# A change to a kernel

A Trainium2 kernel in raw Bass. Each change is traced through the code before it is run; then its result is given, and at the end why.

## The inputs

From the reference program:

~~~python
kernel_name = 'mk_gnn_resnorm_d1_gnn_r64_60270e'
_drawn_inputs = setup_inputs
def setup_inputs(seed: int=0):
    np.random.seed(seed)
    _w = jnp.asarray
    def _rec_inputs():
        import jax
        import jax.numpy as jnp
        _gk = jax.random.key(seed)
        x = -0.000202 + 1 * jax.random.normal(jax.random.fold_in(_gk, 1), (50000, 128), jnp.float32)
        src = jax.random.randint(jax.random.fold_in(_gk, 2), (12500,), 0, 50000, jnp.int32)
        dst = jnp.minimum((50000 * jax.random.uniform(jax.random.fold_in(_gk, 3), (12500,)) ** 2.0).astype(jnp.int32), 49999)
        _o = jnp.argsort(dst, stable=True)
        src = src[_o]
        dst = dst[_o]
        edge_attr_128 = -5.16925e-05 + 1.00005 * jax.random.normal(jax.random.fold_in(_gk, 11), (12500, 128), jnp.float32)
        return (x, src, dst, edge_attr_128)
    x, src, dst, edge_attr_128 = _rec_inputs()
    def _L0_gnn_setup():
        import jax, jax.numpy as jnp
        import numpy as np
        N_NODES = 50000
        N_EDGES = 12500
        X_DIM = 128
        HID = 128
        IN_CH = X_DIM + HID
        OUT_CH = 128
        key = jax.random.key(seed)
        ks = jax.random.split(key, 10)
        x = jax.random.normal(ks[0], (N_NODES, X_DIM), dtype=jnp.float32)
        edge_index = jax.random.randint(ks[1], (2, N_EDGES), 0, N_NODES, dtype=jnp.int64)
        edge_attr = jax.random.normal(ks[2], (N_EDGES, HID), dtype=jnp.float32)
        def lin(k, fan_in, fan_out):
            k1, k2 = jax.random.split(k)
            bound = 1.0 / np.sqrt(fan_in)
            W = jax.random.uniform(k1, (fan_in, fan_out), minval=-bound, maxval=bound, dtype=jnp.float32)
            b = jax.random.uniform(k2, (fan_out,), minval=-bound, maxval=bound, dtype=jnp.float32)
            return (W, b)
        W0, b0 = lin(ks[3], IN_CH, HID)
        W2, b2 = lin(ks[4], HID, HID)
        W3, b3 = lin(ks[5], HID, OUT_CH)
        return {'x': x, 'edge_index': edge_index, 'edge_attr': edge_attr, 'W0': W0, 'b0': b0, 'W2': W2, 'b2': b2, 'W3': W3, 'b3': b3}
    _L0_gnn_all = _L0_gnn_setup()
    _L0_gnn_in = {k: v for k, v in _L0_gnn_all.items() if k in ('W0', 'b0', 'W2', 'b2', 'W3', 'b3')}
    del _L0_gnn_all
    return {'x': x, 'src': src, 'dst': dst, 'edge_attr_128': edge_attr_128, 'L0_gnn_W0': _L0_gnn_in['W0'], 'L0_gnn_b0': _L0_gnn_in['b0'], 'L0_gnn_W2': _L0_gnn_in['W2'], 'L0_gnn_b2': _L0_gnn_in['b2'], 'L0_gnn_W3': _L0_gnn_in['W3'], 'L0_gnn_b3': _L0_gnn_in['b3']}
def setup_inputs(seed=0):
    import zlib
    import numpy as np
    out = dict(_drawn_inputs(seed))
    spreads = {}
    factors = {'L0_gnn_b0': 5.114}
    for name, (base, spread) in spreads.items():
        noise = np.random.default_rng([zlib.crc32(name.encode()), seed]).standard_normal(out[name].shape)
        drawn = base * np.exp(spread * noise) if base else spread * noise
        out[name] = jnp.asarray(drawn.astype(out[name].dtype))
    for name, factor in factors.items():
        out[name] = (out[name] * factor).astype(out[name].dtype)
    return out
~~~

## The kernel

This version passes the check below. Parts that the changes do not touch are left out, as marked.

~~~python
from contextlib import ExitStack
import concourse.bass as bass
from concourse import mybir
ALU = mybir.AluOpType
ACT = mybir.ActivationFunctionType
AX_X = mybir.AxisListType.X
F32 = mybir.dt.float32
BF16 = mybir.dt.bfloat16
I32 = mybir.dt.int32
P = 128
J = 4
EPS = 1e-5
SKIP = 65536.0
ID_BITS = 14
KEY_MASK = 65535
SIGN = 31
TOP = 2 ** 30
PAD = 2.0 ** 127
def gnn_resnorm(nc, x, src, attr, W0, b0, W2, b2, W3, b3, x_items, pairs, word_rows, key_rows, out):
    N, F = x.shape
    E = src.shape[0]
    EP = 125
    EC = E // EP
    assert F == P and E == EP * EC and EC % J == 0 and EC <= P
    assert N <= KEY_MASK and N < SKIP and E <= 2 ** ID_BITS and E < P * P
    ROWS = J * P
    COLS = J * EP
    ND = -(-N // ROWS)
    NE = EC // J
    WORD_ROWS = -(-E // P)
    ROW_BITS = 9
    assert ROWS == 1 << ROW_BITS
    SLOTS = 4
    SUM_SLOTS = 3
    AHEAD = 3
    Z = 3
    H = 3
    X = 7
    ROOT_SLOTS = 2
    DENSE_BETWEEN = 2
    ITEMS = [("dense", d) for d in range(ND - DENSE_BETWEEN * (NE - 1))]
    for g in range(NE):
        ITEMS.append(("edge", g))
        if g < NE - 1:
            ITEMS += [("dense", len(ITEMS) - g - 1 + n) for n in range(DENSE_BETWEEN)]
    LAST = len(ITEMS)
    ITEMS.append(("last", 0))
    NI = len(ITEMS)
    DENSE_AT = [c for c in range(NI) if ITEMS[c][0] == "dense"]
    EDGE_AT = [c for c in range(NI) if ITEMS[c][0] == "edge"]
    assert [ITEMS[c][1] for c in DENSE_AT] == list(range(ND)) and [ITEMS[c][1] for c in EDGE_AT] == list(range(NE))
    ALONE = 6
    ROOTS = [(c, c + 1) for c in range(0, NI - ALONE, 2)] + [(c,) for c in range(NI - ALONE, NI)]
    ROOT_OF = [r for r in range(len(ROOTS)) for c in ROOTS[r]]
    assert [c for items in ROOTS for c in items] == list(range(NI))
    LOG = 7
    def distances(k, low, high):
        return [1 << b for b in reversed(range(k)) if low <= b < high]
    first = sum(([("flip", k - 1, 0)] * (k > 1) + [("compare", k, d) for d in distances(k, 0, LOG)]
                 for k in range(1, LOG + 1)), [])
    GROUP = 4
    GROUPS = [first[n:n + GROUP] for n in range(0, len(first), GROUP)]
    TURNED = []
    for k in range(LOG + 1, 2 * LOG + 1):
        for run_of in ([("flip", k - 1, 0)] + [("compare", k, d >> LOG) for d in distances(k, LOG, 2 * LOG)],
                       [("take", k, 0)] + [("compare", k, d) for d in distances(k, 0, LOG)]):
            TURNED.append(len(GROUPS))
            half = len(run_of) if len(run_of) <= GROUP else -(-len(run_of) // 2)
            GROUPS += [run_of[n:n + half] for n in range(0, len(run_of), half)]
    DONE = [1]
    for group in GROUPS:
        DONE.append(DONE[-1] + len(group))
    NET_AT = [1]
    for group in GROUPS:
        NET_AT.append((NET_AT[-1] + len(group)) % 2)
    OUT_STEP = [c + 7 if len(ROOTS[ROOT_OF[c]]) == 2 else c + 6 for c in range(NI)]
    SORT_AT = 1
    KEY_AT = SORT_AT + len(GROUPS)
    TURN_AT = KEY_AT + 3
    SHIFT_AT = KEY_AT
    MASK_LEAD = 3
    PAIR_X = {2 + 3 * g // 2: g for g in range(NE)}
    PAIR_ATTR = {2 + g: g for g in range(NE)}
    SUM_LEAD = 2
    SUM_AT = [EDGE_AT[g] - SUM_LEAD - (g == NE - 1) for g in range(NE)]
    SUMS = {SUM_AT[g]: g for g in range(NE)}
    END_AT = SUM_AT[-1] + 1
    STEPS_END = NI + 7
    FUSED_FROM = 8
    FUSED_TO = TURN_AT + 6
    WARM_UP = 6
    PROMPT = min(d for d in range(ND) if OUT_STEP[DENSE_AT[d]] > DENSE_AT[ND - 1 - AHEAD])
    assert max(PAIR_X) + 4 < min(SUMS) and TURN_AT + 4 < min(SUMS) - MASK_LEAD
    assert SUM_AT[-1] > EDGE_AT[-2] - 1 and END_AT + 2 == EDGE_AT[-1] and EDGE_AT[-1] + 1 == LAST
    with ExitStack() as ctx:
        def sb(name, shape, dt=F32):
            return ctx.enter_context(nc.sbuf_tensor(name, shape, dt))
        def psum(name):
            return ctx.enter_context(nc.psum_tensor(name, [P, J * P], F32))
        def sem(name):
            return ctx.enter_context(nc.semaphore(name))
        side_ps = psum("side_ps")
        l1_ps = [psum(f"l1_ps{k}") for k in range(2)]
        l2_ps = [psum(f"l2_ps{k}") for k in range(2)]
        z_ps = [psum(f"z_ps{k}") for k in range(Z)]
# ... lines 106 to 114 left out
        bias_x = sb("bias_x", [P, 1])
        bias1 = sb("bias1", [P, 1])
        neg_b0 = sb("neg_b0", [P, 1])
        b0_plus = sb("b0_plus", [P, 1])
# ... lines 119 to 164 left out
        same = sb("same", [P, 2 * J, EP])
# ... lines 166 to 183 left out
        xT = sb("xT", [P, X, J * P])
        e1 = sb("e1", [P, 2, J * P])
        e2 = sb("e2", [P, 2, J * P])
        h1 = sb("h1", [P, H, J * P])
        h2 = sb("h2", [P, H, J * P])
        sq = sb("sq", [P, 2, J, P])
# ... lines 190 to 206 left out
        bias_x_ready = sem("bias_x_ready")
        parts_split = sem("parts_split")
        bias_rows_ready = sem("bias_rows_ready")
        neg_b0_ready = sem("neg_b0_ready")
        below_ready = sem("below_ready")
        net_done = sem("net_done")
        net_turned = sem("net_turned")
        keyA_ready = sem("keyA_ready")
        keys_stored = sem("keys_stored")
        key_ready = sem("key_ready")
        edge_ready = sem("edge_ready")
        words_stored = sem("words_stored")
        words_loaded = sem("words_loaded")
        words_turned = sem("words_turned")
        key_mm = sem("key_mm")
        target_known = sem("target_known")
        target_turned = sem("target_turned")
        target_ready = sem("target_ready")
        ends_ready = sem("ends_ready")
        same_ready = sem("same_ready")
        same_free = sem("same_free")
        sum_ready = sem("sum_ready")
        parts_ready = sem("parts_ready")
        last_ready = sem("last_ready")
        last_turned = sem("last_turned")
        last_sum_ready = sem("last_sum_ready")
        end_sum_mm = sem("end_sum_mm")
        end_sum_ready = sem("end_sum_ready")
        x_end_loaded = sem("x_end_loaded")
        turn_ready = sem("turn_ready")
        xT_ready = sem("xT_ready")
        edge_xT_ready = sem("edge_xT_ready")
        l1_ready = sem("l1_ready")
        exp1_ready = sem("exp1_ready")
        min1_ready = sem("min1_ready")
        h1_ready = sem("h1_ready")
        l2_ready = sem("l2_ready")
        exp2_ready = sem("exp2_ready")
        min2_ready = sem("min2_ready")
        h2_ready = sem("h2_ready")
        z_ready = sem("z_ready")
        z_seeded = sem("z_seeded")
        means_ready = sem("means_ready")
        shift_split = sem("shift_split")
        shift_turned = sem("shift_turned")
        shift_ready = sem("shift_ready")
        shift_spread = sem("shift_spread")
        above1_ready = sem("above1_ready")
        above2_ready = sem("above2_ready")
        ssq_ready = sem("ssq_ready")
        log_ready = sem("log_ready")
        seed_ready = sem("seed_ready")
        newton_step = sem("newton_step")
        rstd_ready = sem("rstd_ready")
        o_ready = sem("o_ready")
        keyB_loaded = [sem(f"keyB_loaded{k}") for k in range(SLOTS)]
        x_fetched = [sem(f"x_fetched{k}") for k in range(SLOTS)]
        x_paired = [sem(f"x_paired{k}") for k in range(SLOTS)]
        attr_paired = sem("attr_paired")
        pair_got = [sem(f"pair_got{k}") for k in range(SLOTS)]
        dense_out = sem("dense_out")
        x_loaded = [sem(f"x_loaded{k}") for k in range(SLOTS)]
        stored = [sem(f"stored{k}") for k in range(SLOTS)]
        scattered = sem("scattered")
        scatter_on = sem("scatter_on")
        def at_least(eng, semaphore, value):
            if value > 0:
                eng.wait_ge(semaphore, value)
        def got(g):
            return 16 * J * (g // SLOTS + 1)
        def is_dense(c):
            return ITEMS[c][0] == "dense"
        def item_in(c):
            return 0 <= c < NI
        def is_edge(c):
            return ITEMS[c][0] == "edge"
        def blocks(c):
            return 1 if c == LAST else J
        def rows(c):
            return P if is_dense(c) else EC if c == LAST else EP
        def cols(c):
            return blocks(c) * rows(c)
        def root_cols(r):
            return (P, 2 * J) if len(ROOTS[r]) == 2 else (rows(ROOTS[r][0]), blocks(ROOTS[r][0]))
        def root_at(c):
            return J * ROOTS[ROOT_OF[c]].index(c)
        def fused(s):
            return FUSED_FROM <= s < KEY_AT and s % 2 == 0 or KEY_AT <= s < FUSED_TO
        def spared(s):
            return s < KEY_AT and not fused(s)
        def below_count(c):
            return sum(spared(n + 1) for n in range(c + 1))
        def run(parts, beside):
            beside = list(beside)
            for part in parts:
                part()
                if beside:
                    beside.pop(0)()
            for part in beside:
                part()
        block = ctx.enter_context(nc.Block())
        @block.sync
        def _(sp):
# ... lines 310 to 313 left out
            def rows_of(ap, d):
                first = N - ROWS if d == ND - 1 else d * ROWS
                return ap[first:first + ROWS, :].rearrange("(p j) f -> p (j f)", p=P)
            def load(d):
                if d >= SLOTS:
                    sp.wait_ge(xT_ready, d - SLOTS + 1)
                sp.dma_start(x_sb[:, d % SLOTS, :], x_items[d * P:(d + 1) * P, :]).then_inc(x_loaded[d % SLOTS], 16)
            def store(d):
                sp.wait_ge(o_ready, DENSE_AT[d] + 1)
                if d == ND - 1:
                    sp.wait_ge(stored[(d - 1) % SLOTS], 16 * ((d - 1) // SLOTS + 1))
                sp.dma_start(rows_of(out, d), o_sb[:, d % SLOTS, :]).then_inc(stored[d % SLOTS], 16)
            def confirm(d):
                sp.wait_ge(stored[d % SLOTS], 16 * (d // SLOTS + 1))
                sp.sem_inc(dense_out, 1)
                confirmed[0] = d
            confirmed = [-1]
            def pair_x(g):
                k = g % SLOTS
                sp.wait_ge(x_fetched[k], 16 * J * (g // SLOTS + 1))
                sp.dma_start(pairs.rearrange("(p c) f -> p c f", p=EP)[:, J * g:J * g + J, 0:P],
                             x_early[0:EP, k, :, :]).then_inc(x_paired[k], 16)
            def pair_attr(g):
                last = min(E, ROWS * (g + 1))
                sp.dma_start(pairs[ROWS * g:last, P:2 * P], attr[ROWS * g:last, :]).then_inc(attr_paired, 16)
            def load_keys(g):
                k = g % SLOTS
                at_least(sp, same_ready, J * (g - SLOTS + 1))
                sp.dma_start(keyB[:, k, :],
                             key_rows[g * COLS:g * COLS + COLS].rearrange("(a e) -> a e", a=1).to_broadcast([P, COLS]))\
                    .then_inc(keyB_loaded[k], 16)
# ... lines 345 to 347 left out
            for c in range(STEPS_END):
# ... lines 349 to 351 left out
                if c == KEY_AT + 1:
                    sp.wait_ge(words_stored, 16)
                    sp.dma_start(words[0:EC, :], word_rows[0:E].rearrange("(c e) -> c e", e=EP)).then_inc(words_loaded, 16)
                if item_in(c) and is_dense(c) and ITEMS[c][1] + AHEAD < ND:
                    load(ITEMS[c][1] + AHEAD)
                if item_in(c - 7) and is_dense(c - 7):
                    d = ITEMS[c - 7][1]
                    store(d)
                    if d >= PROMPT:
# ... lines 361 to 366 left out
                if c in PAIR_X:
                    pair_x(PAIR_X[c])
                if c == TURN_AT + 1:
                    sp.wait_ge(keyA_ready, 1)
                    sp.dma_start(key_rows.rearrange("(c e) -> c e", e=EP), keyA[0:EC, :]).then_inc(keys_stored, 16)
                if c == TURN_AT + 3:
                    sp.wait_ge(keys_stored, 16)
                    for g in range(SLOTS):
                        load_keys(g)
                if c in SUMS and SUMS[c] + SLOTS < NE:
                    load_keys(SUMS[c] + SLOTS)
        @block.gpsimd
        def _(pool):
# ... lines 380 to 385 left out
            def fetch_x(g):
                k = g % SLOTS
                at_least(pool, x_paired[k], 16 * (g // SLOTS))
                for j in range(J):
                    nc.gpsimd.indirect_dma_start(
                        out=x_early[0:EP, k, j, :], out_offset=None, in_=x[:, :],
                        in_offset=bass.IndirectOffsetOnAxis(ap=src_i[0:EP, J * g + j:J * g + j + 1], axis=0),
                    ).then_inc(x_fetched[k], 16)
# ... lines 394 to 402 left out
            def may_scatter(c):
                need = pool.value_load(dense_need[0:1, c:c + 1], min_val=1, max_val=ND)
                pool.wait_ge(dense_out, need)
                pool.sem_inc(scatter_on, 1)
            def scatter_out(g):
                pool.wait_ge(o_ready, EDGE_AT[g] + 1)
                for c in range(J * g, J * g + J):
                    if g >= NE - 2:
                        may_scatter(c)
                    elif c == J * g:
# ... lines 413 to 417 left out
            pool.wait_ge(src_loaded, 16)
            for g in range(NE):
                fetch_x(g)
            for k in range(SLOTS):
                pool.wait_ge(x_paired[k], 16 * len(range(k, NE, SLOTS)))
            pool.wait_ge(attr_paired, 16 * NE)
            pool.wait_ge(edge_ready, 1)
            for g in range(NE):
                gather(g)
            pool.wait_ge(ends_ready, 1)
# ... lines 428 to 431 left out
            pool.wait_ge(target_ready, 1)
            for g in range(NE):
                scatter_out(g)
            pool.wait_ge(dense_out, ND)
            pool.wait_ge(o_ready, LAST + 1)
            nc.gpsimd.indirect_dma_start(
# ... lines 438 to 442 left out
        def _(pe):
            T = nc.tensor
            def warm_up():
                pe.wait_ge(zeros_made, 1)
                for k in range(WARM_UP):
                    T.matmul(z_ps[2][:, 0:P], zeros[:], zeros[:], start=True, stop=True)
            def bias2_product():
                pe.wait_ge(w2_loaded, 16)
                T.matmul(z_ps[0][:, 0:1], w2[:], minus_one[:], start=True, stop=True).then_inc(setup_mm, 1)
            def bias_x_products():
                pe.wait_ge(b_loaded, 16 * 3)
                pe.wait_ge(w3c_ready, 1)
                T.matmul(z_ps[1][:, 0:1], center[:], b_in[:, 2:3], start=True, stop=False)
                T.matmul(z_ps[1][:, 0:1], w3c[:], minus_one[:], start=False, stop=True).then_inc(setup_mm, 1)
            def bias1_product():
                pe.wait_ge(bias_x_ready, 1)
                T.matmul(z_ps[2][:, 0:1], w0x[:], bias_x[:], start=True, stop=True)
            def turn_b0():
                pe.wait_ge(parts_split, 1)
                T.transpose(z_ps[2][0:3, P:2 * P], bias_parts[:], ident[:]).then_inc(setup_mm, 1)
            def turn_net(n):
                pe.wait_ge(net_done, DONE[TURNED[n]])
                T.transpose(side_ps[:, (n % 2) * P:(n % 2 + 1) * P], net[:, NET_AT[TURNED[n]], :], ident[:])\
                    .then_inc(net_turned, 1)
            def turn_words():
                pe.wait_ge(words_loaded, 16)
                T.transpose(side_ps[0:EP, P:P + EC], words[0:EC, :], ident[0:EC, 0:EC]).then_inc(words_turned, 1)
            def row_keys():
                pe.wait_ge(keyA_ready, 2)
                T.matmul(side_ps[0:EC, 3 * P:3 * P + 1], next_row[0:EC, 0:EC], end_next[0:EC, :], start=True, stop=True)
                pe.wait_ge(key_ready, 1)
                T.matmul(side_ps[:, 0:EC], first_row[0:EP, :], key[0:EP, :], start=True, stop=True)
                T.matmul(side_ps[:, P:P + EC], last_row[0:EP, :], key[0:EP, :], start=True, stop=True).then_inc(key_mm, 1)
            def turn_target():
                pe.wait_ge(target_known, 1)
                pe.wait_ge(ends_ready, 1)
                T.transpose(side_ps[0:EP, 2 * P:2 * P + EC], target[0:EC, :], ident[0:EC, 0:EC]).then_inc(target_turned, 1)
            def turn_shift():
                pe.wait_ge(shift_split, 1)
                pe.wait_ge(target_ready, 1)
                T.transpose(side_ps[0:3, 0:P], shift_parts[:], ident[:]).then_inc(shift_turned, 1)
            def spread_shift():
                pe.wait_ge(shift_ready, 1)
                T.matmul(side_ps[0:EP, P:2 * P], ones_row[0:3, 0:EP], shift_rows[0:3, :], start=True, stop=True)\
                    .then_inc(shift_spread, 1)
            def sums(g):
                def some(half):
                    def do():
                        if half == 0:
                            pe.wait_ge(pair_got[g % SLOTS], got(g))
                            at_least(pe, sum_ready, g)
                        for j in range(2 * half, 2 * half + 2):
                            c = J * g + j
                            pe.wait_ge(same_ready, c + 1)
                            T.matmul(side_ps[:, j * EP:(j + 1) * EP], pair_edge[0:EP, c, P:2 * P], same[0:EP, c % (2 * J), :],
                                     start=True, stop=True).then_inc(same_free, 1)
                    return do
                if g == 0:
                    pe.wait_ge(target_ready, 1)
                    pe.wait_ge(shift_ready, 2)
                else:
                    pe.wait_ge(edge_xT_ready, g)
                return [some(0), some(1)]
            def turn_last():
                pe.wait_ge(last_ready, 1)
                T.transpose(side_ps[0:EC, 0:P], lastT[:], ident[:]).then_inc(last_turned, 1)
            def end_sums():
                pe.wait_ge(edge_xT_ready, NE)
                T.matmul(side_ps[:, P:P + EC], last_sum[0:EC, :], end_mask[0:EC, :], start=True, stop=True)\
                    .then_inc(end_sum_mm, 1)
            def add_bias(ps, n, done):
                T.matmul(ps, bias_rows[0:3, :], ones_row[0:3, 0:n], start=False, stop=True).then_inc(done, 1)
            def layer1(s, c):
                n = cols(c)
                d = ITEMS[c][1]
                if is_dense(c):
                    pe.wait_ge(x_loaded[d % SLOTS], 16 * (d // SLOTS + 1))
                    x_in = x_sb[:, d % SLOTS, :]
                else:
                    pe.wait_ge(edge_xT_ready, NE + 1 if c == LAST else d + 1)
                    x_in = xT[:, c % X, 0:n]
                at_least(pe, h1_ready, c - 1)
                ps = l1_ps[c % 2][:, 0:n]
                alone = is_dense(c) and not fused(s)
                mm = T.matmul(ps, w0x[:], x_in, start=True, stop=alone)
                if alone:
# ... lines 529 to 534 left out
                else:
                    g = ITEMS[c][1]
                    pe.wait_ge(sum_ready, g + 1)
                    T.matmul(ps, w0e[:], sumT[:, g % SUM_SLOTS, 0:n], start=False, stop=True).then_inc(l1_ready, 1)
            def turn(c):
# ... lines 540 to 542 left out
                else:
                    pe.wait_ge(pair_got[ITEMS[c][1] % SLOTS], got(ITEMS[c][1]))
                if c == LAST:
                    pe.wait_ge(end_sum_ready, 1)
                elif c == EDGE_AT[-1]:
                    pe.wait_ge(last_sum_ready, 1)
                else:
                    pe.wait_ge(sum_ready, ITEMS[c][1] + 1)
                for j in range(blocks(c)):
                    rows_in = x_end[0:q, :] if c == LAST else pair_edge[0:q, J * ITEMS[c][1] + j, 0:P]
                    mm = T.transpose(side_ps[:, j * q:(j + 1) * q], rows_in, ident[0:q, 0:q])
                mm.then_inc(turn_ready, 1)
            def layer2(c):
                n = cols(c)
                pe.wait_ge(h1_ready, c + 1)
                at_least(pe, h2_ready, c - 1)
                T.matmul(l2_ps[c % 2][:, 0:n], w2[:], h1[:, c % H, 0:n], start=True, stop=True).then_inc(l2_ready, 1)
            def layer3(c):
                q = rows(c)
                pe.wait_ge(h2_ready, c + 1)
                if is_dense(c):
                    pe.wait_ge(xT_ready, ITEMS[c][1] + 1)
                at_least(pe, o_ready, c - Z + 1)
                if ITEMS[c][0] == "edge":
                    pe.wait_ge(z_seeded, ITEMS[c][1] + 1)
                for j in range(blocks(c)):
                    z = z_ps[c % Z][0:q, j * P:(j + 1) * P]
                    if ITEMS[c][0] != "edge":
                        T.matmul(z, xT[:, c % X, j * q:(j + 1) * q], center[:], start=j == 0, stop=False, skip_group_check=True)
                    mm = T.matmul(z, h2[:, c % H, j * q:(j + 1) * q], w3c[:], start=False, stop=True, skip_group_check=True)
                mm.then_inc(z_ready, 1)
            warm_up()
            pe.wait_ge(w0x_loaded, 16)
            for c in range(STEPS_END):
                if c == 7:
                    pe.wait_ge(consts_made, 5)
                    pe.wait_ge(bias_rows_ready, 1)
                if c == EDGE_AT[0]:
                    pe.wait_ge(w0e_loaded, 16)
                parts = []
                if item_in(c - 1):
                    parts.append(lambda: layer1(c, c - 1))
                if item_in(c + 1) and not is_dense(c + 1):
                    parts.append(lambda: turn(c + 1))
                if item_in(c - 3):
                    parts.append(lambda: layer2(c - 3))
                if item_in(c - 5):
                    parts.append(lambda: layer3(c - 5))
                beside = []
                if c == 1:
                    beside = [bias2_product]
                elif c == 2:
                    beside = [bias_x_products, lambda: None, bias1_product]
                elif c == 5:
                    beside = [lambda: None, turn_b0]
                elif c - SORT_AT in TURNED:
                    beside = [lambda: None, lambda: None, lambda: turn_net(TURNED.index(c - SORT_AT))]
                elif c == TURN_AT:
                    beside = [lambda: None, lambda: None, turn_words]
                elif c == TURN_AT + 1:
                    beside = [lambda: None, lambda: None, row_keys]
                elif c == TURN_AT + 3:
                    beside = [lambda: None, lambda: None, turn_target]
                elif c == TURN_AT + 4:
                    beside = [lambda: None, lambda: None, turn_shift]
                elif c == TURN_AT + 5:
                    beside = [lambda: None, lambda: None, spread_shift]
                elif c in SUMS:
                    beside = sums(SUMS[c])
                elif c == END_AT:
                    beside = [lambda: None, turn_last]
                elif c == EDGE_AT[-1] - 1:
                    beside = [lambda: None, lambda: None, lambda: None, end_sums]
                run(parts, beside)
        @block.scalar
        def _(act):
            A = nc.scalar
            def copy_sums(g):
                n = COLS
                act.wait_ge(same_free, J * (g + 1))
                at_least(act, l1_ready, EDGE_AT[g - SUM_SLOTS] + 1 if g >= SUM_SLOTS else 0)
                at_least(act, parts_ready, g - SUM_SLOTS + 1)
                A.copy(sumT[:, g % SUM_SLOTS, 0:n], side_ps[:, 0:n]).then_inc(sum_ready, 1)
            def turned(c):
                n = cols(c)
                if is_dense(c):
                    d = ITEMS[c][1]
                    act.wait_ge(x_loaded[d % SLOTS], 16 * (d // SLOTS + 1))
                    if c == 0:
                        act.wait_ge(bias_x_ready, 1)
                    turned_x = x_sb[:, d % SLOTS, :]
                else:
                    act.wait_ge(turn_ready, NE + 1 if c == LAST else ITEMS[c][1] + 1)
                    turned_x = side_ps[:, 0:n]
                A.activation(xT[:, c % X, 0:n], turned_x, ACT.Identity, bias=bias_x[:, 0:1])\
                    .then_inc(xT_ready if is_dense(c) else edge_xT_ready, 1)
            def exp(c, ps, ready, bias, e, done):
                n = cols(c)
                act.wait_ge(ready, c + 1)
                A.activation(e[:, c % 2, 0:n], ps[:, 0:n], ACT.Exp, bias=bias[:, 0:1]).then_inc(done, 1)
            def below(c, ps):
                act.wait_ge(l1_ready, c + 1)
                A.activation(e1[:, c % 2, :], ps[:, :], ACT.Relu, bias=neg_b0[:, 0:1], scale=-1.0).then_inc(below_ready, 1)
            def exp_below(c):
                act.wait_ge(below_ready, below_count(c))
                A.activation(e1[:, c % 2, :], e1[:, c % 2, :], ACT.Exp, scale=-1.0).then_inc(exp1_ready, 1)
            def above(c, ps, used, bias, h, done):
                n = cols(c)
                act.wait_ge(used, c - H + 1)
                A.activation(h[:, c % H, 0:n], ps[:, 0:n], ACT.Relu, bias=bias[:, 0:1]).then_inc(done, 1)
            def squares(c):
                q = rows(c)
                b = blocks(c)
                r = ROOT_OF[c]
                at = root_at(c)
                act.wait_ge(z_ready, c + 1)
                if len(ROOTS[r]) == 1:
                    act.wait_ge(rstd_ready, r - ROOT_SLOTS + 1)
                for j in range(b):
                    t = A.activation(sq[0:q, c % 2, j, :], z_ps[c % Z][0:q, j * P:(j + 1) * P], ACT.Square,
                                     scale=float(P) ** -0.5, accum_out=ssq[0:q, r % ROOT_SLOTS, at + j:at + j + 1])
                t.then_inc(ssq_ready, 1)
                if c == ROOTS[r][-1]:
                    q, n = root_cols(r)
                    y = seed[0:q, r % ROOT_SLOTS, 0:n]
                    act.wait_ge(ssq_ready, c + 1)
                    A.activation(y, ssq[0:q, r % ROOT_SLOTS, 0:n], ACT.Ln, bias=eps[0:q, 0:1]).then_inc(log_ready, 1)
                    act.wait_ge(log_ready, r + 1)
                    A.activation(y, y, ACT.Exp, scale=-0.5).then_inc(seed_ready, 1)
            act.dma_start(x_sb[:, 0, :], x_items[0:P, :]).then_inc(x_loaded[0], 16)
            act.dma_start(w2[:], W2[:, :]).then_inc(w2_loaded, 16)
            act.dma_start(w3[:], W3[:, :]).then_inc(w3_loaded, 16)
            A.preload_act_table_set("natural_log_exp_and_others")
            act.wait_ge(b_loaded, 16 * 3)
            for c in range(STEPS_END):
                if c == 2:
                    act.wait_ge(bias2_ready, 1)
                if c == 1:
                    act.wait_ge(neg_b0_ready, 1)
                if c == EDGE_AT[0] + 1:
                    act.wait_ge(bias_rows_ready, 1)
                parts = []
                if item_in(c - 1):
                    bias = bias1 if not is_dense(c - 1) else minus_one if fused(c) else b_in
                    if spared(c):
                        parts.append(lambda: below(c - 1, l1_ps[(c - 1) % 2]))
                    else:
                        parts.append(lambda: exp(c - 1, l1_ps[(c - 1) % 2], l1_ready, bias, e1, exp1_ready))
                    if is_edge(c - 1):
                        parts.append(lambda: above(c - 1, l1_ps[(c - 1) % 2], l2_ready, bias1, h1, above1_ready))
                copies = [] if c == 1 else [0, 1] if c == 2 else [c - 1] if item_in(c - 1) and is_dense(c - 1) else []
                if item_in(c + 1) and not is_dense(c + 1):
                    copies.append(c + 1)
                for n in copies:
                    parts.append(lambda n=n: turned(n))
                if item_in(c - 1) and spared(c):
                    parts.append(lambda: exp_below(c - 1))
                if item_in(c - 3):
                    parts.append(lambda: exp(c - 3, l2_ps[(c - 3) % 2], l2_ready, bias2, e2, exp2_ready))
                    if is_edge(c - 3):
                        parts.append(lambda: above(c - 3, l2_ps[(c - 3) % 2], z_ready, bias2, h2, above2_ready))
                if c in SUMS:
                    parts.append(lambda: copy_sums(SUMS[c]))
                if item_in(c - 5):
                    parts.append(lambda: squares(c - 5))
                run(parts, [])
        @block.vector
        def _(dve):
            chain = [0]
            def link(ins):
                chain[0] += 1
                ins.then_inc(dve_chain, 1)
                dve.wait_ge(dve_chain, chain[0])
            V = nc.vector
            def constants():
                V.memset(zeros[:], 0.0)
                V.memset(minus_one[:], -1.0).then_inc(zeros_made, 1)
                V.memset(eps[:], EPS)
                V.memset(ssq[:], 1.0)
                V.memset(net[:, 0, :], PAD)
                dve.wait_ge(consts_made, 2)
                V.tensor_copy(prow_f[:], prow_i[:])
                link(V.tensor_copy(diff[:], diff_i[:]))
                V.tensor_scalar(ident[:], diff[:], 0.0, None, ALU.is_equal)
                link(V.tensor_scalar(center[:], diff[:], 0.0, -1.0 / P, ALU.is_equal, ALU.add))
            def row_constants():
                V.memset(dup[:], 0.0)
                V.tensor_scalar(next_row[:], diff[:], 1.0, None, ALU.is_equal)
                V.tensor_scalar(first_row[:], zeros[:], prow_f[:, 0:1], 0.0, ALU.add, ALU.is_equal)
                V.tensor_scalar(last_row[:], zeros[:], prow_f[:, 0:1], float(EP - 1), ALU.add, ALU.is_equal)
            def center_w3():
                dve.wait_ge(w3_loaded, 16)
                link(V.reduce_sum(w3_sum[:], w3[:], AX_X))
                link(V.tensor_scalar(w3_mean[:], w3_sum[:], 1.0 / P, None, ALU.mult))
                V.tensor_scalar(w3c[:], w3[:], w3_mean[:, 0:1], None, ALU.subtract).then_inc(w3c_ready, 1)
            def make_neg_b0():
                dve.wait_ge(b_loaded, 16 * 3)
                V.tensor_scalar(neg_b0[:], b_in[:, 0:1], -1.0, None, ALU.mult).then_inc(neg_b0_ready, 1)
                V.tensor_scalar(b0_plus[:], b_in[:, 0:1], 1.0, None, ALU.add)
                link(V.tensor_scalar(bias_rest[:], b_in[:, 0:1], 1.0, None, ALU.add))
            def make_bias2():
                dve.wait_ge(setup_mm, 1)
                link(V.tensor_scalar(bias2[:], z_ps[0][:, 0:1], b_in[:, 1:2], None, ALU.add))
                V.tensor_scalar(neg_bias2[:], bias2[:], -1.0, None, ALU.mult).then_inc(bias2_ready, 1)
            def make_bias_x():
                dve.wait_ge(setup_mm, 2)
                V.tensor_copy(bias_x[:], z_ps[1][:, 0:1]).then_inc(bias_x_ready, 1)
            def split_b0(part):
                link(V.tensor_copy(bias_low[:], bias_rest[:]))
                if part < 2:
                    link(V.tensor_copy(bias_parts[:, part:part + 1], bias_low[:]))
                    link(V.tensor_tensor(bias_rest[:], bias_rest[:], bias_parts[:, part:part + 1], ALU.subtract))
                else:
                    V.tensor_copy(bias_parts[:, part:part + 1], bias_low[:]).then_inc(parts_split, 1)
            def split_shift(part):
                if part == 0:
                    link(V.tensor_copy(shift_rest[:], bias_x[:]))
                link(V.tensor_copy(shift_low[:], shift_rest[:]))
                if part < 2:
                    link(V.tensor_copy(shift_parts[:, part:part + 1], shift_low[:]))
                    link(V.tensor_tensor(shift_rest[:], shift_rest[:], shift_parts[:, part:part + 1], ALU.subtract))
                else:
                    V.tensor_copy(shift_parts[:, part:part + 1], shift_low[:]).then_inc(shift_split, 1)
            def keep_shift():
                dve.wait_ge(shift_turned, 1)
                V.tensor_copy(shift_rows[0:3, :], side_ps[0:3, 0:P]).then_inc(shift_ready, 1)
            def keep_spread():
                dve.wait_ge(shift_spread, 1)
                V.tensor_copy(shift_all[0:EP, :], side_ps[0:EP, P:2 * P]).then_inc(shift_ready, 1)
            def seed_z(c):
                g = ITEMS[c][1]
                dve.wait_ge(means_ready, g + 1)
                dve.wait_ge(shift_ready, 2)
                dve.wait_ge(o_ready, c - Z + 1)
                for j in range(J):
                    t = V.scalar_tensor_tensor(out=z_ps[c % Z][0:EP, j * P:(j + 1) * P], in0=pair_edge[0:EP, J * g + j, 0:P],
                                               scalar=neg_mean[0:EP, g % 2, j:j + 1], in1=shift_all[0:EP, :],
                                               op0=ALU.add, op1=ALU.add)
                t.then_inc(z_seeded, 1)
            def make_bias1():
                dve.wait_ge(setup_mm, 3)
                link(V.tensor_tensor(bias1[:], b_in[:, 0:1], z_ps[2][:, 0:1], ALU.subtract))
                V.tensor_scalar(neg_bias1[:], bias1[:], -1.0, None, ALU.mult)
                V.tensor_copy(bias_rows[0:3, :], z_ps[2][0:3, P:2 * P]).then_inc(bias_rows_ready, 1)
            def pack():
# ... lines 788 to 799 left out
            def make_flips():
                for k in range(LOG):
                    last = V.tensor_scalar(flips[:, k, :], word_half[:], k, SIGN, ALU.logical_shift_right, ALU.logical_shift_left)
                link(last)
            def sort_group(n):
                half = [NET_AT[n]]
                done = [DONE[n]]
                def one(m):
                    op, k, d = GROUPS[n][m]
                    to = net[:, 1 - half[0], :]
                    if m == 0 and n in TURNED:
                        t = TURNED.index(n)
                        dve.wait_ge(net_turned, t + 1)
# ... lines 813 to 830 left out
                def some(first, last):
                    def do():
                        for m in range(first, min(last, len(GROUPS[n]))):
                            one(m)
                    return do
# ... lines 836 to 864 left out
            def run_ends():
# ... lines 866 to 871 left out
                V.tensor_copy(end_i[0:EC, 1:2], end_target[0:EC, :])
                V.tensor_scalar(all_need[0:1, :], ends[0:1, :], float(N - ROWS), float(ND), ALU.is_ge, ALU.mult)
                link(V.tensor_copy(dense_need[0:1, :], ends[0:1, :]))
                link(V.tensor_scalar(dense_need[0:1, :], dense_need[0:1, :], ROW_BITS, None, ALU.logical_shift_right))
                link(V.tensor_scalar(dense_need[0:1, :], dense_need[0:1, :], 1, ND, ALU.add, ALU.min))
                V.tensor_tensor(dense_need[0:1, :], dense_need[0:1, :], all_need[0:1, :], ALU.max).then_inc(ends_ready, 1)
            def keep_target():
                dve.wait_ge(target_turned, 1)
                V.tensor_copy(target_i[0:EP, :], side_ps[0:EP, 2 * P:2 * P + EC]).then_inc(target_ready, 1)
            def masks(g):
                def one(j):
                    def do():
                        c = J * g + j
                        if j == 0:
                            dve.wait_ge(keyB_loaded[g % SLOTS], 16 * (g // SLOTS + 1))
                        at_least(dve, same_free, c + 1 - 2 * J)
                        V.tensor_scalar(same[0:EP, c % (2 * J), :], keyB[0:EP, g % SLOTS, EP * j:EP * j + EP],
                                        key[0:EP, c:c + 1], None, ALU.is_equal).then_inc(same_ready, 1)
                    return do
                return [one(j) for j in range(J)]
            def keep_parts(g):
                dve.wait_ge(sum_ready, g + 1)
                spans = sumT[:, g % SUM_SLOTS, :].rearrange("p (j q) -> p j q", q=EP)
                V.tensor_copy(end_parts[:, J * g:J * g + J, :], spans[:, :, 0:EP:EP - 1]).then_inc(parts_ready, 1)
            def last_parts():
                dve.wait_ge(parts_ready, NE)
                V.tensor_copy(lastT[:, EC - 1:EC], end_parts[:, EC - 1:EC, 1])
                link(V.tensor_tensor(tails[:, 1:EC], end_parts[:, 1:EC, 0], goes_on[:, 1:EC], ALU.mult))
                V.tensor_tensor(lastT[:, 0:EC - 1], end_parts[:, 0:EC - 1, 1], tails[:, 1:EC], ALU.add).then_inc(last_ready, 1)
            def keep_last():
                dve.wait_ge(last_turned, 1)
                V.tensor_copy(last_sum[0:EC, :], side_ps[0:EC, 0:P]).then_inc(last_sum_ready, 1)
            def keep_end_sums():
                dve.wait_ge(end_sum_mm, 1)
                V.tensor_copy(end_sumT[:], side_ps[:, P:P + EC]).then_inc(end_sum_ready, 1)
            def elu_above(c, ps):
                dve.wait_ge(exp1_ready, c + 1)
                V.scalar_tensor_tensor(out=h1[:, c % H, :], in0=ps[:, :], scalar=b0_plus[:, 0:1], in1=e1[:, c % 2, :],
                                       op0=ALU.add, op1=ALU.max).then_inc(h1_ready, 1)
            def elu_joined(c, e, exp_ready, h, above_ready, done):
                n = cols(c)
                dve.wait_ge(exp_ready, c + 1)
                dve.wait_ge(above_ready, ITEMS[c][1] + 1)
                V.scalar_tensor_tensor(out=h[:, c % H, 0:n], in0=e[:, c % 2, 0:n], scalar=1.0, in1=h[:, c % H, 0:n],
                                       op0=ALU.min, op1=ALU.add).then_inc(done, 1)
            def elu(add_first, c, ps, bias, neg_bias, e, exp_ready, min_ready, h, done):
                n = cols(c)
                dve.wait_ge(exp_ready, c + 1)
                if add_first:
                    V.scalar_tensor_tensor(out=h[:, c % H, 0:n], in0=e[:, c % 2, 0:n], scalar=1.0, in1=ps[:, 0:n],
                                           op0=ALU.min, op1=ALU.max).then_inc(done, 1)
                    return
                mins[min_ready] = mins.get(min_ready, 0) + 1
                V.tensor_scalar(e[:, c % 2, 0:n], e[:, c % 2, 0:n], 1.0, bias[:, 0:1], ALU.min, ALU.add).then_inc(min_ready, 1)
                dve.wait_ge(min_ready, mins[min_ready])
                V.scalar_tensor_tensor(out=h[:, c % H, 0:n], in0=ps[:, 0:n], scalar=neg_bias[:, 0:1],
                                       in1=e[:, c % 2, 0:n], op0=ALU.max, op1=ALU.add).then_inc(done, 1)
            mins = {}
            def root(r):
                q, n = root_cols(r)
                y, t = seed[0:q, r % ROOT_SLOTS, 0:n], newton[0:q, r % 2, 0:n]
                dve.wait_ge(seed_ready, r + 1)
                V.scalar_tensor_tensor(out=t, in0=y, scalar=-0.5, in1=y, op0=ALU.mult, op1=ALU.mult).then_inc(newton_step, 1)
                dve.wait_ge(newton_step, 2 * r + 1)
                V.scalar_tensor_tensor(out=t, in0=ssq[0:q, r % ROOT_SLOTS, 0:n], scalar=EPS, in1=t, op0=ALU.add, op1=ALU.mult)\
                    .then_inc(newton_step, 1)
                dve.wait_ge(newton_step, 2 * r + 2)
                V.scalar_tensor_tensor(out=rstd[0:q, r % 2, 0:n], in0=t, scalar=1.5, in1=y, op0=ALU.add, op1=ALU.mult)\
                    .then_inc(rstd_ready, 1)
            def take_means(g):
                dve.wait_ge(pair_got[g % SLOTS], got(g))
                at_least(dve, z_seeded, g - 1)
                link(V.reduce_sum(neg_mean[0:EP, g % 2, :], pair_edge[0:EP, J * g:J * g + J, 0:P], AX_X))
                V.tensor_scalar(neg_mean[0:EP, g % 2, :], neg_mean[0:EP, g % 2, :], -1.0 / P, None, ALU.mult).then_inc(means_ready, 1)
            def normalise(c):
                q = rows(c)
                b = blocks(c)
                kind, n = ITEMS[c]
                r = ROOT_OF[c]
                at = root_at(c)
                dve.wait_ge(rstd_ready, r + 1)
                if kind == "dense":
                    at_least(dve, stored[n % SLOTS], 16 * (n // SLOTS))
                    rows_out = o_sb[:, n % SLOTS, :].rearrange("p (j f) -> p j f", j=J)
                elif kind == "edge":
                    rows_out = pair_edge[0:EP, J * n:J * n + J, 0:P]
                else:
                    rows_out = x_end[0:EC, :].rearrange("p (j f) -> p j f", j=1)
                V.tensor_tensor(rows_out, z_ps[c % Z][0:q, 0:b * P].rearrange("p (j f) -> p j f", j=b),
                                rstd[0:q, r % 2, at:at + b].rearrange("p (j a) -> p j a", a=1).to_broadcast([q, b, P]),
                                ALU.mult).then_inc(o_ready, 1)
            constants()
            pack()
            make_neg_b0()
            make_flips()
            center_w3()
            make_bias2()
            for c in range(STEPS_END):
                def first_layer():
                    if item_in(c - 1):
                        bias, neg_bias = (b_in, neg_b0) if is_dense(c - 1) else (bias1, neg_bias1)
                        if is_edge(c - 1):
                            elu_joined(c - 1, e1, exp1_ready, h1, above1_ready, h1_ready)
                        elif spared(c):
                            elu_above(c - 1, l1_ps[(c - 1) % 2])
                        else:
                            elu(fused(c), c - 1, l1_ps[(c - 1) % 2], bias, neg_bias, e1, exp1_ready, min1_ready, h1, h1_ready)
                def second_layer():
                    if item_in(c - 3) and is_edge(c - 3):
                        elu_joined(c - 3, e2, exp2_ready, h2, above2_ready, h2_ready)
                    elif item_in(c - 3):
                        elu(False, c - 3, l2_ps[(c - 3) % 2], bias2, neg_bias2, e2, exp2_ready, min2_ready, h2, h2_ready)
                def scale():
                    if item_in(c - 6) and ROOTS[ROOT_OF[c - 6]][1:] == (c - 6,):
                        root(ROOT_OF[c - 6])
                def output():
                    for n in range(NI):
                        if OUT_STEP[n] == c:
                            if len(ROOTS[ROOT_OF[n]]) == 1:
                                root(ROOT_OF[n])
                            normalise(n)
                beside = []
                if SORT_AT <= c < KEY_AT:
                    beside = [lambda: None] * (c - SORT_AT in TURNED) + sort_group(c - SORT_AT)
                elif c == TURN_AT:
                    beside = [lambda: None, lambda: None, lambda: None, sorted_keys]
                elif c == TURN_AT + 1:
                    beside = [lambda: None, lambda: None, lambda: None, targets]
                elif c == TURN_AT + 2:
                    beside = [lambda: None, lambda: None, lambda: None, run_ends]
                elif c == TURN_AT + 3:
                    beside = [lambda: None, lambda: None, lambda: None, keep_target]
                elif SHIFT_AT <= c < SHIFT_AT + 3:
                    beside = [lambda: None, lambda: None, lambda: None, lambda: split_shift(c - SHIFT_AT)]
                elif c == TURN_AT + 4:
                    beside = [lambda: None, lambda: None, lambda: None, keep_shift]
                elif c == TURN_AT + 5:
                    beside = [lambda: None, lambda: None, lambda: None, keep_spread]
                elif c + MASK_LEAD in SUMS:
                    beside = masks(SUMS[c + MASK_LEAD])
                elif c == END_AT:
                    beside = [last_parts, lambda: None, lambda: None, keep_last]
                elif c == EDGE_AT[-1] - 1:
                    beside = [lambda: None, lambda: None, lambda: None, keep_end_sums]
                parts = [scale, first_layer, output, second_layer]
                if c == 1:
                    parts = [make_bias_x, first_layer, lambda: split_b0(0), second_layer]
                elif c in (2, 3):
                    parts = [lambda: split_b0(c - 1), first_layer, output, second_layer]
                elif c == 6:
                    parts = [scale, first_layer, make_bias1, second_layer]
                elif c == KEY_AT:
                    parts = [scale, first_layer, output, second_layer, row_constants]
                run(parts, beside)
                if item_in(c - 4) and is_edge(c - 4):
                    seed_z(c - 4)
                if item_in(c - 3) and ITEMS[c - 3][0] == "edge":
                    take_means(ITEMS[c - 3][1])
                if c in SUMS:
                    keep_parts(SUMS[c])
_INS = ['x', 'src', 'edge_attr_128', 'L0_gnn_W0', 'L0_gnn_b0', 'L0_gnn_W2', 'L0_gnn_b2', 'L0_gnn_W3', 'L0_gnn_b3']
def kernel(**inputs):
    import numpy as _np
    import concourse.bacc as _bacc
    from concourse import mybir as _mybir
    from concourse.bass_utils import run_bass_kernel_spmd as _run
    nc = _bacc.Bacc("TRN2", target_bir_lowering=False, num_devices=1)
    arrays, args = {}, []
    for name in _INS:
        a = _np.ascontiguousarray(inputs[name])
        arrays[f"in_{name}_dram"] = a
        args.append(nc.dram_tensor(f"in_{name}_dram", a.shape, _mybir.dt.from_np(a.dtype), kind="ExternalInput").ap())
    x_in = inputs['x']
    starts = [min(c * J * P, x_in.shape[0] - J * P) for c in range(-(-x_in.shape[0] // (J * P)))]
    turned = _np.concatenate([x_in[n:n + J * P].reshape(P, J, P).transpose(2, 1, 0).reshape(P, J * P) for n in starts])
    arrays["x_items_dram"] = _np.ascontiguousarray(turned)
    x_items = nc.dram_tensor("x_items_dram", turned.shape, _mybir.dt.from_np(turned.dtype), kind="ExternalInput").ap()
    edges = inputs['src'].shape[0]
    pairs = nc.dram_tensor("pairs_dram", (edges, 2 * P), _mybir.dt.float32, kind="Internal").ap()
    word_rows = nc.dram_tensor("word_rows_dram", (-(-edges // P) * P,), _mybir.dt.float32, kind="Internal").ap()
    key_rows = nc.dram_tensor("key_rows_dram", (edges,), _mybir.dt.float32, kind="Internal").ap()
    out = nc.dram_tensor("out_0_dram", inputs['x'].shape, _mybir.dt.float32, kind="ExternalOutput").ap()
    gnn_resnorm(nc, *args, x_items, pairs, word_rows, key_rows, out)
    r = _run(nc, [arrays], core_ids=[0])
    return r.results[0]["out_0_dram"]
~~~

## The check

Each version is built for the chip and then run in the instruction-level simulator with its race detector on. The run must end, and the outputs must be finite and agree with the reference within bounds. A version can fail by a data race, a semaphore race, a deadlock, NaN or inf, wrong values, a read of memory that it has not written, or a refusal by the build. The simulator fills memory that was never written with NaN and refuses most reads of bytes that still belong to an earlier tile.

## Change 1, to the kernel above

~~~diff
--- before.py
+++ after.py
@@ -38,13 +38,15 @@
     X = 7
     ROOT_SLOTS = 2
     DENSE_BETWEEN = 2
-    ITEMS = [("dense", d) for d in range(ND - DENSE_BETWEEN * (NE - 1))]
+    DENSE_AFTER = 2
+    ITEMS = [("dense", d) for d in range(ND - DENSE_BETWEEN * (NE - 1) - DENSE_AFTER)]
     for g in range(NE):
         ITEMS.append(("edge", g))
         if g < NE - 1:
             ITEMS += [("dense", len(ITEMS) - g - 1 + n) for n in range(DENSE_BETWEEN)]
     LAST = len(ITEMS)
     ITEMS.append(("last", 0))
+    ITEMS += [("dense", d) for d in range(ND - DENSE_AFTER, ND)]
     NI = len(ITEMS)
     DENSE_AT = [c for c in range(NI) if ITEMS[c][0] == "dense"]
     EDGE_AT = [c for c in range(NI) if ITEMS[c][0] == "edge"]
@@ -251,7 +253,6 @@
         shift_turned = sem("shift_turned")
         shift_ready = sem("shift_ready")
         shift_spread = sem("shift_spread")
-        above1_ready = sem("above1_ready")
         above2_ready = sem("above2_ready")
         ssq_ready = sem("ssq_ready")
         log_ready = sem("log_ready")
@@ -688,8 +689,6 @@
                         parts.append(lambda: below(c - 1, l1_ps[(c - 1) % 2]))
                     else:
                         parts.append(lambda: exp(c - 1, l1_ps[(c - 1) % 2], l1_ready, bias, e1, exp1_ready))
-                    if is_edge(c - 1):
-                        parts.append(lambda: above(c - 1, l1_ps[(c - 1) % 2], l2_ready, bias1, h1, above1_ready))
                 copies = [] if c == 1 else [0, 1] if c == 2 else [c - 1] if item_in(c - 1) and is_dense(c - 1) else []
                 if item_in(c + 1) and not is_dense(c + 1):
                     copies.append(c + 1)
@@ -970,9 +969,7 @@
                 def first_layer():
                     if item_in(c - 1):
                         bias, neg_bias = (b_in, neg_b0) if is_dense(c - 1) else (bias1, neg_bias1)
-                        if is_edge(c - 1):
-                            elu_joined(c - 1, e1, exp1_ready, h1, above1_ready, h1_ready)
-                        elif spared(c):
+                        if spared(c):
                             elu_above(c - 1, l1_ps[(c - 1) % 2])
                         else:
                             elu(fused(c), c - 1, l1_ps[(c - 1) % 2], bias, neg_bias, e1, exp1_ready, min1_ready, h1, h1_ready)
@@ -1022,9 +1019,9 @@
                     parts = [scale, first_layer, make_bias1, second_layer]
                 elif c == KEY_AT:
                     parts = [scale, first_layer, output, second_layer, row_constants]
+                if item_in(c - 4) and is_edge(c - 4):
+                    parts = [scale, first_layer, output, lambda: seed_z(c - 4), second_layer]
                 run(parts, beside)
-                if item_in(c - 4) and is_edge(c - 4):
-                    seed_z(c - 4)
                 if item_in(c - 3) and ITEMS[c - 3][0] == "edge":
                     take_means(ITEMS[c - 3][1])
                 if c in SUMS:
~~~

### Trace

1. Hunks in order.
 - ITEMS: `DENSE_AFTER = 2` shortens the dense prefix and puts two dense items behind `("last", 0)`. It moves EDGE_AT, LAST, SUM_AT, END_AT, PROMPT and every slot index taken from c.
 - Semaphores: `above1_ready` is removed.
 - Scalar queue: the edge `above(...)` into h1 is removed.
 - Vector queue, `first_layer`: edge items now use `elu`, touching e1, h1, `min1_ready` and l1_ps.
 - Vector queue, `seed_z`: it moves from after `run` to between `output` and `second_layer`, touching z_ps, `z_seeded` and `o_ready`.

2. Item numbers. N=50000 gives ND=98; E=12500 gives EC=100 and NE=25. The prefix is 98-48-2 = 48 dense items. After edge g is appended, the list holds 48+3g+1 entries, so `len(ITEMS) - g - 1 + n` is 48+2g+n. The in-between items are therefore dense 48..95, and the tail is 96 and 97. NI stays 124. EDGE_AT[g]=48+3g, so the last edge is at 120, LAST=121, and the tail dense items are at 122 and 123. The assert on consecutive numbering holds.

3. Roots and stores. The pairs run to (116,117), with singles 118..123. Item 123 has OUT_STEP 129 and its store is at step 130, inside STEPS_END=131. DENSE_AT[94]=118, so dense 97 is loaded there, before its use at step 124. PROMPT becomes 90 (item 112, 112+7 > 118). The final scatter waits for `dense_out` ND, which the tail stores can supply, and for `o_ready` 122. Part of the confirm code is left out and is not judged.

4. Edge elu, layer 1. From step 49 onward `fused(c)` and `spared(c)` are both false, so `elu(False, ...)` runs. It rewrites e1 in place, waits on `min_ready` with the counted value, then takes max of l1_ps with neg_bias1 and adds. Is the result the same? min(e,1)+b+max(z,-b) equals min(e,1)+relu(z+b), and exp used bias1, so yes. Only one input is in PSUM.

5. Hazards of step 4. h1[c%3] was last read by layer2(c-3). The Vector queue waited for `exp2_ready` of that item one step earlier, and that follows its `l2_ready`. For e1, exp of item c follows `l1_ready` c+1, and layer1(c) waited for `h1_ready` c-1, so elu(c-2) has finished. l1_ps reuse has the same wait. All printed waits on `above1_ready` went with the semaphore. Closed.

6. seed_z. For edge item i at step i+4 it waits for `means_ready` g+1, issued at step i+3, and `o_ready` i-2. The latter needs items 0..i-3 normalised, and OUT_STEP[i-3] is at most i+4. `output` stands ahead of `seed_z` in the new parts list, so there is no wait on a later instruction of the same queue. The bank i%3 was last used by item i-3, whose normalise is covered by that wait. PE's layer3(i) at step i+5 waits for `z_seeded`. Closed.

7. Does the earlier start of the edges collide with the sort schedule? `first` has 1+3+4+5+6+7+8 = 34 operations, which is 9 groups. For k=8..14 the first runs have 2..8 operations: 1+1+1+2+2+2+2 = 11 groups. The second runs have 8 operations, two groups each, 14 in all. So len(GROUPS)=34, KEY_AT=35 and TURN_AT=38.

8. SUM_AT[g]=46+3g, except SUM_AT[24]=117; END_AT=118. The asserts give 38+4=42 < 46 for PAIR_X, and TURN_AT+4=42 < 46-3=43. Also 117 > 116, 118+2=120 and 120+1=121. All pass, so no assert stops the build.

9. The Vector queue picks one `beside` by an elif chain. Masks for group g are due at c = SUM_AT[g]-3, which is 43 for g=0. But TURN_AT+5 is also 43, and `elif c == TURN_AT + 5: ... keep_spread` stands before `elif c + MASK_LEAD in SUMS: beside = masks(...)`. At step 43 only keep_spread is taken, and `masks(0)` is never emitted. Before the change it was due at 45, which no other branch claimed. The assert only guards TURN_AT+4.

10. Consequence for the counters. Does PE simply stop at sums(0)? At step 46 it waits for `same_ready` 1..4. The Vector queue at step 46 has 46+3=49=SUM_AT[1], so it issues masks(1) with c=4..7. Its `keyB_loaded[1]` wait is met by the load at step 41, and `same_free` needs c+1-8 ≤ 0, so nothing blocks it. The first increment comes after `scale`, before first_layer. The second needs only layer1(45), which PE issues before some(0). The third follows output. The fourth follows second_layer(43), whose layer2(43) lies between some(0) and some(1) on PE. So `same_ready` does reach 4 and there is no hang here.

11. What PE then reads. sums(0) takes `same[0:EP, c % (2 * J), :]` for c=0..3, slots 0..3. masks(1) wrote slots 4..7. The first writer of slots 0..3 is masks(2) at step 49, gated by `same_free` 1 and so behind these reads. The printed constants do not set `same`. These matmuls therefore read SBUF that no printed instruction wrote, filled with NaN, and the result would go through side_ps into sumT.

12. Are later groups racing? sums(1) reads slots 4..7 after `same_ready` 5..8, issued by masks(2), and masks(1) is earlier on that queue with its increments already counted. masks(3) rewrites slots 4..7 only after `same_free` 5..8. load_keys(4) rewrites keyB slot 0 after `same_ready` 4, with no reader of it left. No race is seen. At the end `same_ready` totals 96 while sums(24) at step 117 wants 97, so a permanent wait follows, but 71 steps after the unwritten read.

13. Weighing. The vanished `masks(0)` is certain on every schedule. The first thing met is PE's read of never-written `same` slots at step 46. The same fault could be reported as NaN, and the hang at step 117 comes only if nothing stops the run earlier. The forecast is a failure by reading unwritten memory.

Verdict before the run: it reads memory that it has not written, or goes out of bounds (chance of passing: 3 in 100).

### Result

The version read memory that it had not written, or went out of bounds.

~~~text
RuntimeError: Attempt to read data for sbuf tensor same (id: 65) accessed memory that's uninitialized
~~~

## Trying a fix

Step 9 found it, and step 11 gives the read. The message's `same` (id 65) is the mask tensor whose slots 0..3 `sums(0)` reads; `masks(0)` lost step 43 to `keep_spread`. The repair must issue both there, keeping the shortened prefix that moved the masks.

~~~diff
--- before.py
+++ after.py
@@ -1005,4 +1005,6 @@
                 elif c == TURN_AT + 5:
                     beside = [lambda: None, lambda: None, lambda: None, keep_spread]
+                    if c + MASK_LEAD in SUMS:
+                        beside += masks(SUMS[c + MASK_LEAD])
                 elif c + MASK_LEAD in SUMS:
                     beside = masks(SUMS[c + MASK_LEAD])
~~~

`run` issues the four masks after `keep_spread`, so slots 0..3 are filled and `same_ready` reaches 100 in group order. `keyB_loaded[0]` comes from the load at step 41, and PE's step 43 needs no mask, so no cyclic wait appears. All later mask steps are unclaimed. The remaining risk is the dense tail behind LAST, whose store confirmations rest partly on left-out lines, and the earlier edge start; both look sound. Chance of passing: 87 in 100.

The patched version passed the check.

The run confirms that `masks(0)` and `keep_spread` can both be issued at step 43, without a hang or a race; the patched version was not run on a chip. The patch cures the fault and keeps every part of the change. It gives up one overlap: group 0's four masks no longer alternate with the step's parts but follow `second_layer`. Step 43 was a choice, not a necessity as the try's "must issue both there" has it: no branch of the chain claims step 44, which also comes before `sums(0)` at step 46.

## Why change 1 failed

The rule comes from the code: an elif chain takes one branch per step on a queue, so work that falls due on a step already claimed is dropped without an error, and a counting semaphore does not tell which group raised it. Before the change only the distance between the first mask step and the claimed steps kept the two apart, and the assert does not guard `TURN_AT + 5`, the last step claimed ahead of the mask branch.

A chip would be harmed too (not run): the matmuls would use leftover bytes, and PE would then wait at the last group's sums for an increment that nothing supplies.

The trace in hindsight. The forecast was right. Step 9 decided it, and steps 10 and 11 showed that the next group's counts let PE through to unwritten slots. Two details of step 1 are false. Not every slot index taken from `c` moves: items 0..47 keep their numbers, and each edge item moves by two, so its `c % 2` indices stay. The step also lists `PROMPT` among the values that the change moves, but `PROMPT` is 90 both before (item 111, 118 > 117) and after (item 112, 119 > 118). Neither touches the verdict. The result settles the doubt of step 13 about how the fault would be reported: as an uninitialized read, ahead of the permanent wait. That wait has the same origin and is gone in the patched version, where `masks(0)` is emitted. Step 3 left the hidden confirm lines unjudged; the patched version passed with them as they are.

To carry over. When a change moves items in a step-driven schedule, recompute every step claimed by an exclusive elif chain on each queue and check that no two branches share one, or that the branch taken issues the work of both; an assert that guards the neighbouring step does not cover it.
